# A change to a kernel

A Trainium2 kernel in raw Bass. Each change is traced through the code before it is run; then its result is given, and at the end why.

## The inputs

From the reference program:

~~~python
kernel_name = 'mk_cond_resid_d2_seqx_r2_091e92'
~~~

The reference program's inputs, by name, type and shape:

~~~text
x: float32 [8, 512, 2048]
itok_B_4_50: int32 [8]
itok_B_0_7: int32 [8]
L0_cond_A: float32 [64, 2048, 16]
L0_cond_B: float32 [64, 16, 2048]
L1_cond_W: float32 [2048, 2048]
L1_cond_Wr: float32 [8, 2048]
L1_cond_A: float32 [8, 16, 2048]
L1_cond_B: float32 [8, 2048, 16]
~~~

## The kernel

This version passes the check below. Parts that the changes do not touch are left out, as marked.

~~~python
import concourse.bass as bass
from concourse import mybir
from contextlib import ExitStack
class Count:
    def __init__(self, sem, per, start=0, step=1):
        self.sem, self.per, self.start, self.step = sem, per, start, step
    def after(self, batch, n):
        return (batch * self.per + (self.start + n)) * self.step
def adapted_moe_lora_kernel(nc, x, adapter_ids, language_ids, A0, B0, W, Wr, A, Bm, out):
    f32, f32r, i32, u32 = mybir.dt.float32, mybir.dt.float32r, mybir.dt.int32, mybir.dt.uint32
    ALU = mybir.AluOpType
    ACT = mybir.ActivationFunctionType
    P = 128
    NB, T, D = x.shape
    NAD, _, R = A0.shape
    E = Wr.shape[0]
    LANG_BIAS, SCALING = 5.0, 2.0
    KT = D // P
    TT = T // P
    CW = 512
    NC = D // CW
    OJ = CW // P
    ER = E * R
    NAUX = ER + E
    AW = NAUX + R
    LOW = 256
    PPC = KT + 1
    PIECES = NC * PPC
    RING = 4
    AHEAD = RING - 1
    PAIRS = NC * KT // 2
    WBUF = 4
    XQ = 4
    NXQ = KT // XQ
    assert NB * R == P and ER == P and PIECES % RING == 0 and PAIRS % WBUF == 0 and TT == OJ == 4
    wt_scr = nc.dram_tensor("wt_scr", (NC, KT // 2, P, 2, CW), f32, kind="Internal").ap()
    g_scr = nc.dram_tensor("g_scr", (2, P, D + NAUX), f32, kind="Internal").ap()
    ctx = ExitStack()
    with ctx:
        def sem(name):
            return ctx.enter_context(nc.semaphore(name))
        def sb(name, shape, dt, c=ctx):
            return c.enter_context(nc.sbuf_tensor(name, shape, dt))
        ident = sb("ident", [P, P], f32)
        iota = sb("iota", [P, E], f32)
        bias = sb("bias", [P, NB, E], f32)
        awb = sb("awb", [P, KT, 2, AW], f32r)
        b0t = sb("b0t", [P, KT, P], f32)
        bt = sb("bt", [P, D], f32)
        xst = [sb(f"xst{i}", [P, TT, XQ * P], f32) for i in range(2)]
        w32 = [sb(f"w32_{i}", [P, 2, CW], f32) for i in range(WBUF)]
        wst = sb("wst", [P, RING, CW], f32)
        a0n = wst[:, :, :].rearrange("p a n -> p (a n)").rearrange("p (k n) -> p k n", k=KT)
        d_a0 = sem("d_a0")
        d_x = [sem(f"d_x{i}") for i in range(2)]
        d_raw = [sem(f"d_raw{i}") for i in range(WBUF)]
        x_in = [Count(s, NXQ // 2, step=16) for s in d_x]
        x_v = x.rearrange("b (t p) n -> b p t n", p=P)
        raw_v = W.rearrange("(c j p) (m n) -> c m p j n", c=NC, p=P, n=2 * P)
        def raw_load(e, b, n):
            if n >= WBUF:
                e.wait_ge(c_wt, 2 * (n - WBUF) + 2)
            c, m = divmod(n, KT // 2)
            e.dma_start(raw(n), raw_v[c, m]).then_inc(d_raw[n % WBUF], 16)
        def raw(n):
            return w32[n % WBUF][:, :, :].rearrange("p a n -> p (a n)").rearrange("p (j n) -> p j n", j=OJ)
        s1 = ExitStack()
        with s1:
            an = sb("an", [P, D], f32, s1)
            wrn = sb("wrn", [E, D], f32, s1)
            b0n = sb("b0n", [P, D], f32, s1)
            bn = sb("bn", [P, E, KT, R], f32, s1)
            bnj = sb("bnj", [P, KT, ER], f32, s1)
            ids = sb("ids", [1, NB], i32, s1)
            lid = sb("lid", [P, NB], i32, s1)
            lidf = sb("lidf", [P, NB], f32, s1)
            ioi = sb("ioi", [P, E], i32, s1)
            xp = [s1.enter_context(nc.psum_tensor(f"xp{i}", [P, CW], f32)) for i in range(2)]
            bp = [s1.enter_context(nc.psum_tensor(f"bp{i}", [P, CW], f32)) for i in range(2)]
            d_ids, d_lid, d_a, d_b0, d_bn = (sem(n) for n in ("d_ids", "d_lid", "d_a", "d_b0", "d_bn"))
            c_pool, c_xp, c_xd, c_bp, c_ba, c_b0, c_lang = (
                sem(n) for n in ("c_pool", "c_xp", "c_xd", "c_bp", "c_ba", "c_b0", "c_lang"))
            with nc.Block() as block:
                @block.gpsimd
                def _(e):
                    e.memset(ident[:, :], 0.0).then_inc(c_pool, 1)
                    e.iota(ioi[:, :], pattern=[[1, E]], base=0, channel_multiplier=0).then_inc(c_pool, 1)
                    e.wait_ge(c_pool, 2)
                    e.affine_select(out=ident[:, :], in_=ident[:, :], compare_op=ALU.not_equal, fill=1.0, base=0,
                                    pattern=[[-1, P]], channel_multiplier=1).then_inc(c_pool, 1)
                    e.tensor_copy(iota[:, :], ioi[:, :]).then_inc(c_pool, 1)
                    e.wait_ge(d_bn, 16)
                    for m in range(E):
                        e.tensor_copy(bnj[:, :, m * R:(m + 1) * R], bn[:, m, :, :]).then_inc(c_pool, 1)
                @block.sync
                def _(e):
                    e.dma_start(bn[:, :, :, :], Bm.rearrange("e (p j) r -> p e j r", p=P)).then_inc(d_bn, 16)
                    e.dma_start(an[:, :], A.rearrange("e r d -> (e r) d")).then_inc(d_a, 16)
                    e.dma_start(wrn[:, :], Wr).then_inc(d_a, 16)
                    e.wait_ge(d_a, 32)
                    for q in range(2):
                        e.dma_start(xst[q][:, :, :], x_v[0, :, :, q * XQ * P:(q + 1) * XQ * P]).then_inc(d_x[q], 16)
                    for n in range(WBUF):
                        raw_load(e, 0, n)
                @block.scalar
                def _(e):
                    e.dma_start(ids[:, :], adapter_ids.rearrange("(a n) -> a n", a=1)).then_inc(d_ids, 16)
                    e.dma_start(lid[:, :], language_ids.rearrange("(a n) -> a n", a=1).to_broadcast([P, NB]))\
                     .then_inc(d_lid, 16)
                    e.wait_ge(d_ids, 16)
                    adapter = [e.value_load(ids[0:1, b:b + 1], min_val=0, max_val=NAD - 1) for b in range(NB)]
                    for b, a in enumerate(adapter):
                        e.dma_start(b0n[b * R:(b + 1) * R, :], B0[bass.ds(a, 1), :, :].rearrange("a r d -> (a r) d"))\
                         .then_inc(d_b0, 16)
                    for b, a in enumerate(adapter):
                        e.dma_start(a0n[:, :, b * R:(b + 1) * R],
                                    A0[bass.ds(a, 1), :, :].rearrange("a (k p) r -> p (a k) r", p=P))\
                         .then_inc(d_a0, 16)
                    bt_v = bt[:, :].rearrange("c (p j) -> c j p", j=KT)
                    for q in range(KT // 4):
                        e.wait_ge(c_bp, q + 1)
                        e.copy(bt_v[:, 4 * q:4 * q + 4, :],
                               bp[q % 2][:, :].rearrange("c (j p) -> c j p", j=4)).then_inc(c_ba, 1)
                    for k in range(KT):
                        e.wait_ge(c_xp, k + 1)
                        e.copy(awb[:, k, 0, 0:NAUX], xp[k % 2][:, 0:NAUX])
                        e.copy(b0t[:, k, :], xp[k % 2][:, NAUX:NAUX + P]).then_inc(c_b0, 1)
                    e.wait_ge(c_b0, KT)
                    e.copy(awb[:, :, 0, NAUX:AW], b0t[:, :, 0:R]).then_inc(c_b0, 1)
                @block.vector
                def _(e):
                    e.wait_ge(c_pool, 4)
                    e.wait_ge(d_lid, 16)
                    e.tensor_copy(lidf[:, :], lid[:, :]).then_inc(c_lang, 1)
                    e.wait_ge(c_lang, 1)
                    e.tensor_tensor(out=bias[:, :, :], in0=iota[:, :].unsqueeze(1).to_broadcast([P, NB, E]),
                                    in1=lidf[:, :].unsqueeze(2).to_broadcast([P, NB, E]), op=ALU.is_equal)\
                     .then_inc(c_lang, 1)
                    e.wait_ge(c_lang, 2)
                    e.tensor_scalar(bias[:, :, :], bias[:, :, :], LANG_BIAS, None, ALU.mult).then_inc(c_lang, 1)
                    for k in range(KT):
                        e.wait_ge(c_b0, k + 1)
                        e.tensor_tensor(out=awb[:, k, 1, 0:NAUX], in0=xp[k % 2][:, 0:NAUX],
                                        in1=awb[:, k, 0, 0:NAUX].bitcast(f32), op=ALU.subtract).then_inc(c_xd, 1)
                    e.wait_ge(c_b0, KT + 1)
                    e.tensor_tensor(out=awb[:, :, 1, NAUX:AW], in0=b0t[:, :, 0:R],
                                    in1=awb[:, :, 0, NAUX:AW].bitcast(f32), op=ALU.subtract).then_inc(c_xd, 1)
                @block.tensor
                def _(e):
                    e.wait_ge(c_pool, 4 + E)
                    for q in range(KT // 4):
                        if q >= 2:
                            e.wait_ge(c_ba, q - 1)
                        for j in range(4):
                            last = e.transpose(bp[q % 2][:, j * P:(j + 1) * P], bnj[:, 4 * q + j, :], ident[:, :])
                        last.then_inc(c_bp, 1)
                    e.wait_ge(d_a, 32)
                    e.wait_ge(d_b0, 16 * NB)
                    for k in range(KT):
                        if k >= 2:
                            e.wait_ge(c_xd, k - 1)
                        cols = slice(k * P, (k + 1) * P)
                        e.transpose(xp[k % 2][:, 0:ER], an[:, cols], ident[:, :])
                        e.transpose(xp[k % 2][:, ER:NAUX], wrn[:, cols], ident[0:E, 0:E])
                        e.transpose(xp[k % 2][:, NAUX:NAUX + P], b0n[:, cols], ident[:, :]).then_inc(c_xp, 1)
        xh = sb("xh", [P, KT, T], f32r)
        xl = sb("xl", [P, KT, T], f32r)
        a0h = sb("a0h", [P, KT, P], f32r)
        a0l = sb("a0l", [P, KT, P], f32r)
        gs = sb("gs", [P, 2, CW], f32r)
        gx = sb("gx", [P, 2, NAUX], f32)
        wh = sb("wh", [P, RING, CW], f32r)
        wl = sb("wl", [P, RING, CW], f32r)
        g48 = sb("g48", [P, D + NAUX], f32r)
        st48 = sb("st48", [P, TT, P], f32)
        bxt = sb("bxt", [P, T], f32r)
        aux = sb("aux", [P, TT, AW], f32)
        auxl = sb("auxl", [P, TT, AW], f32)
        lg = sb("lg", [P, TT, E], f32)
        mx = sb("mx", [P, TT, E], f32)
        ix = sb("ix", [P, TT, E], u32)
        ixf = sb("ixf", [P, TT, 2], f32)
        df = sb("df", [P, TT], f32)
        ex = sb("ex", [P, TT], f32)
        den = sb("den", [P, TT], f32)
        rec = sb("rec", [P, TT], f32)
        wt2 = sb("wt2", [P, TT, 2], f32)
        oh = sb("oh", [P, TT, 2, E], f32)
        ohw = sb("ohw", [P, TT, 2, E], f32)
        gate = sb("gate", [P, TT, E], f32)
        hg = auxl[:, :, 0:ER]
        hgh = sb("hgh", [P, T], f32r)
        hgl = sb("hgl", [P, T], f32r)
        ost = [sb(f"ost{t}", [P, CW], f32) for t in range(TT)]
        acc = [ctx.enter_context(nc.psum_tensor(f"acc{t}", [P, CW], f32)) for t in range(TT)]
        pa = ctx.enter_context(nc.psum_tensor("pa", [P, TT, CW], f32))
        GB, WB, XB = 1, 2, 3
        c_wt, c_diag, c_wc, c_a0, c_gx, c_gm, c_gh, c_gl, d_gs, d_g48 = (
            sem(n) for n in ("c_wt", "c_diag", "c_wc", "c_a0", "c_gx", "c_gm", "c_gh", "c_gl", "d_gs", "d_g48"))
        d_wst = [sem(f"d_wst{i}") for i in range(2)]
        s_w = [sem(f"s_w{i}") for i in range(WBUF)]
        s_o = [sem(f"s_o{t}") for t in range(TT)]
        s_g = sem("s_g")
        s_z = sem("s_z")
        w_in = [Count(s, PAIRS // WBUF, -(PAIRS // WBUF), step=16) for s in s_w]
        o_out = [Count(s, NC, 1, step=16) for s in s_o]
        g_in = Count(s_g, 3, -3, step=16)
        made_hi = Count(sem("s_wh"), PIECES)
        made_lo = Count(sem("s_wl"), PIECES)
        used = Count(sem("s_pe"), PIECES, AHEAD + 1)
        summed = Count(sem("s_acc"), NC * TT)
        ev_act = Count(sem("s_eva"), NC * TT // 2, 2)
        ev_dve = Count(sem("s_evd"), NC * TT // 2, 2)
        x_tp = Count(sem("s_tp"), KT)
        x_hi = Count(sem("s_xh"), KT)
        x_lo = Count(sem("s_xl"), KT)
        aux_pe = Count(sem("s_aux"), 4)
        aux_act = Count(sem("s_axa"), 6)
        aux_dve = Count(sem("s_axd"), 13 + 2 * TT)
        b0_act = Count(sem("s_b0a"), 1)
        b0_dve = Count(sem("s_b0d"), 1, 1)
        def chunk_tile(c, t):
            return TT // 2 * c + t // 2 + 1
        class Steps:
            def __init__(self):
                self.queues = {n: [] for n in ("pe", "act", "dve", "sp")}
            def add(self, engine, step, *args):
                self.queues[engine].append((step, args))
            def run(self, engine, e, b):
                for step, args in self.queues[engine]:
                    step(e, b, *args)
        G_ROWS = ((0, 0), (R, 0), (2 * R, 1))
        def first(b):
            return isinstance(b, int) and b == 0
        def x_bank(b, k):
            return WB if first(b) and k % 2 == 0 else XB
        def x_load(e, b, q):
            if q >= 2 or not first(b):
                e.wait_ge(x_tp.sem, x_tp.after(b, (q - 1) * XQ))
            e.dma_start(xst[q % 2][:, :, :],
                        x_v[bass.ds(b, 1), :, :, q * XQ * P:(q + 1) * XQ * P].rearrange("a p t n -> p (a t) n"))\
             .then_inc(x_in[q % 2].sem, 16)
        def x_transpose(e, b, k):
            q = k // XQ
            if k % XQ == 0:
                e.wait_ge(x_in[q % 2].sem, x_in[q % 2].after(b, q // 2 + 1))
            ahead = 2 if first(b) else 1
            if k >= ahead or not first(b):
                e.wait_ge(x_lo.sem, x_lo.after(b, k + 1 - ahead))
            for t in range(TT):
                last = e.transpose(pa[:, x_bank(b, k), t * P:(t + 1) * P], xst[q % 2][:, t, k % XQ * P:(k % XQ + 1) * P],
                                   ident[:, :])
            last.then_inc(x_tp.sem, 1)
        def x_split_hi(e, b, k):
            e.wait_ge(x_tp.sem, x_tp.after(b, k + 1))
            e.copy(xh[:, k, :], pa[:, x_bank(b, k), :]).then_inc(x_hi.sem, 1)
        def x_split_lo(e, b, k):
            e.wait_ge(x_hi.sem, x_hi.after(b, k + 1))
            e.tensor_tensor(out=xl[:, k, :], in0=pa[:, x_bank(b, k), :], in1=xh[:, k, :].bitcast(f32),
                            op=ALU.subtract).then_inc(x_lo.sem, 1)
        def x_block(s, k, shift):
            for engine, step in (("pe", x_transpose), ("act", x_split_hi), ("dve", x_split_lo)):
                s.add(engine, lambda e, b, k, step=step: step(e, b + shift, k), k)
        def w_load(e, b, n):
            c, kk = divmod(n % PAIRS, KT // 2)
            gone = n - WBUF
            if first(b):
                e.wait_ge(c_wt, 2 * gone + 2)
                e.wait_ge(d_wst[n % 2], 16 * (n % PAIRS // 2 + 1))
            else:
                pieces = gone // (KT // 2) * PPC + gone % (KT // 2) * 2 + 2
                e.wait_ge(made_lo.sem, made_lo.after(b, pieces))
            e.dma_start(w32[n % WBUF][:, :, :], wt_scr[c, kk]).then_inc(w_in[n % WBUF].sem, 16)
        def w_source(b, c, k):
            if k == KT:
                return bt[:, c * CW:(c + 1) * CW]
            return wst[:, k % RING, :] if first(b) else w32[k // 2 % WBUF][:, k % 2, :]
        def w_split_hi(e, b, c, k):
            i = c * PPC + k
            if k < KT and first(b):
                e.wait_ge(c_wc, c * KT + k + 1)
            elif k < KT and k % 2 == 0:
                n = c * KT // 2 + k // 2
                e.wait_ge(w_in[n % WBUF].sem, w_in[n % WBUF].after(b, n // WBUF + 1))
            e.wait_ge(used.sem, used.after(b, i + 1 - RING))
            e.copy(wh[:, i % RING, :], w_source(b, c, k)).then_inc(made_hi.sem, 1)
        def w_split_lo(e, b, c, k):
            i = c * PPC + k
            e.wait_ge(made_hi.sem, made_hi.after(b, i + 1))
            e.tensor_tensor(out=wl[:, i % RING, :], in0=w_source(b, c, k), in1=wh[:, i % RING, :].bitcast(f32),
                            op=ALU.subtract).then_inc(made_lo.sem, 1)
        def add_identity(e, b, c, k):
            j, n = k - OJ * c, (c * KT + k) // 2
            if 0 <= j < OJ:
                e.wait_ge(d_raw[n % WBUF], 16 * (n // WBUF + 1))
                block = raw(n)[:, j, k % 2 * P:(k % 2 + 1) * P]
                e.tensor_tensor(out=block, in0=block, in1=ident[:, :], op=ALU.add).then_inc(c_diag, 1)
        def w_transpose(e, b, c, k):
            w, n = c * KT + k, (c * KT + k) // 2
            if k % 2 == 0:
                e.wait_ge(d_raw[n % WBUF], 16 * (n // WBUF + 1))
            if 0 <= k - OJ * c < OJ:
                e.wait_ge(c_diag, k + 1)
            if w == RING:
                e.wait_ge(aux_dve.sem, aux_dve.after(b, 1))
            if w:
                e.wait_ge(c_wc, w)
            else:
                e.wait_ge(x_lo.sem, x_lo.after(0, KT))
            for j in range(OJ):
                last = e.transpose(pa[:, WB, j * P:(j + 1) * P], raw(n)[:, j, k % 2 * P:(k % 2 + 1) * P], ident[:, :])
            last.then_inc(c_wt, 1)
        def w_copy(e, b, c, k):
            w = c * KT + k
            e.wait_ge(c_wt, w + 1)
            if w >= RING:
                e.wait_ge(d_wst[w // 2 % 2], 16 * (w // 4))
                e.wait_ge(made_lo.sem, (w - RING) // KT * PPC + (w - RING) % KT + 1)
            else:
                e.wait_ge(c_a0, 2)
            e.copy(wst[:, k % RING, :], pa[:, WB, :]).then_inc(c_wc, 1)
        def w_store(e, b, n):
            c, m = divmod(n, KT // 2)
            e.wait_ge(c_wc, 2 * n + 2)
            e.dma_start(wt_scr[c, m], wst[:, n % 2 * 2:n % 2 * 2 + 2, :]).then_inc(d_wst[n % 2], 16)
        def a0_hi(e, b):
            e.wait_ge(d_a0, 16 * NB)
            e.copy(a0h[:, :, :], a0n).then_inc(c_a0, 1)
        def a0_lo(e, b):
            e.wait_ge(c_a0, 1)
            e.tensor_tensor(out=a0l[:, :, :], in0=a0n, in1=a0h[:, :, :].bitcast(f32), op=ALU.subtract)\
             .then_inc(c_a0, 1)
        def g_aux(e, b):
            e.wait_ge(c_a0, 2)
            for k in range(KT):
                for s, w in enumerate((a0h, a0l)):
                    last = e.matmul(pa[:, GB, 0:2 * AW], w[:, k, :], awb[:, k, :, :].rearrange("p s n -> p (s n)"),
                                    start=k + s == 0, stop=k == KT - 1 and s == 1)
            last.then_inc(c_gm, 1)
        def g_aux_lo(e, b):
            e.wait_ge(c_gm, 1)
            e.copy(gx[:, 1, :], pa[:, GB, AW:AW + NAUX]).then_inc(c_gx, 1)
        def g_aux_sum(e, b):
            e.wait_ge(c_gx, 1)
            e.tensor_tensor(out=gx[:, 0, :], in0=pa[:, GB, 0:NAUX], in1=gx[:, 1, :], op=ALU.add).then_inc(c_gx, 1)
        def g_products(e, b, c, k):
            i = c * PPC + k
            if k == 0:
                e.wait_ge(c_gl, c + 1)
            e.wait_ge(made_lo.sem, made_lo.after(b, i + 1))
            s = i % RING
            e.matmul(pa[:, GB, :], a0h[:, k, :], wh[:, s, :], start=k == 0, stop=False)
            e.matmul(pa[:, GB, :], a0h[:, k, :], wl[:, s, :], start=False, stop=False)
            last = e.matmul(pa[:, GB, :], a0l[:, k, :], wh[:, s, :], start=False, stop=k == KT - 1)
            if k == KT - 1:
                last.then_inc(c_gm, 1)
        def g_round(r):
            return (pa[:, GB, :], CW, (r - 1) * CW) if r else (gx[:, 0, :], NAUX, D)
        def g_hi(e, b, r):
            source, n, _ = g_round(r)
            e.wait_ge(c_gm, r + 1) if r else e.wait_ge(c_gx, 2)
            if r:
                e.wait_ge(d_gs, 32 * r)
                e.wait_ge(d_g48, 48 * r)
            e.copy(gs[:, 0, 0:n], source).then_inc(c_gh, 1)
        def g_lo(e, b, r):
            source, n, _ = g_round(r)
            e.wait_ge(c_gh, r + 1)
            e.tensor_tensor(out=gs[:, 1, 0:n], in0=source, in1=gs[:, 0, 0:n].bitcast(f32), op=ALU.subtract)\
             .then_inc(c_gl, 1)
        def g_out(e, b, r):
            _, n, at = g_round(r)
            e.wait_ge(c_gl, r + 1)
            for row, part in G_ROWS:
                e.dma_start(g48[row:row + R, at:at + n].bitcast(f32), gs[0:R, part, 0:n].bitcast(f32))\
                 .then_inc(d_g48, 16)
            for part in range(2):
                e.dma_start(g_scr[part, :, at:at + n], gs[:, part, 0:n].bitcast(f32)).then_inc(d_gs, 16)
        def scratch_done(e, b):
            e.wait_ge(d_gs, 32 * (NC + 1))
            for s in d_wst:
                e.wait_ge(s, 16 * PAIRS // 2)
        def three_products(e, o, h, l, s, start):
            e.matmul(o, h, wh[:, s, :], start=start, stop=False)
            e.matmul(o, h, wl[:, s, :], start=False, stop=False)
            return e.matmul(o, l, wh[:, s, :], start=False, stop=False)
        def products(e, b, c, k):
            i = c * PPC + k
            if first(b) and k < KT:
                g_products(e, b, c, k)
            e.wait_ge(made_lo.sem, made_lo.after(b, i + 1))
            if k == KT and c == 0:
                e.wait_ge(aux_dve.sem, aux_dve.after(b, aux_dve.per))
            for t in range(TT):
                toks = slice(t * P, (t + 1) * P)
                if k == 0:
                    ev = (ev_dve, ev_act)[t % 2]
                    e.wait_ge(ev.sem, ev.after(b, chunk_tile(c - 1, t)))
                if k < KT:
                    last = three_products(e, acc[t][:, :], xh[:, k, toks], xl[:, k, toks], i % RING, k == 0)
                else:
                    last = three_products(e, acc[t][:, :], hgh[:, toks], hgl[:, toks], i % RING, False)
                if t == TT - 1:
                    last.then_inc(used.sem, 1)
                if k == KT:
                    if first(b) and t == 0:
                        e.wait_ge(d_g48, 48 * (c + 2))
                    e.matmul(acc[t][:, :], bxt[:, toks], g48[:, c * CW:(c + 1) * CW], start=False, stop=True)\
                     .then_inc(summed.sem, 1)
        def evacuate(e, b, c, t):
            e.wait_ge(summed.sem, summed.after(b, c * TT + t + 1))
            e.wait_ge(o_out[t].sem, o_out[t].after(b, c))
            if t % 2:
                e.copy(ost[t][:, :], acc[t][:, :]).then_inc(ev_act.sem, 1)
            else:
                e.tensor_copy(ost[t][:, :], acc[t][:, :]).then_inc(ev_dve.sem, 1)
        def store(e, b, c, t):
            ev = (ev_dve, ev_act)[t % 2]
            e.wait_ge(ev.sem, ev.after(b, chunk_tile(c, t)))
            e.dma_start(out[bass.ds(b, 1), t * P:(t + 1) * P, c * CW:(c + 1) * CW].rearrange("a p n -> p (a n)"),
                        ost[t][:, :]).then_inc(o_out[t].sem, 16)
        def g_load(e, b):
            e.wait_ge(summed.sem, summed.after(b, 0))
            for row, part in G_ROWS:
                e.dma_start(g48[row:row + R, :].bitcast(f32), g_scr[part, bass.ds(b * R, R), :]).then_inc(s_g, 16)
        def aux_sums(e, b):
            e.wait_ge(b0_dve.sem, b0_dve.after(b, 0))
            for t in range(TT):
                toks = slice(t * P, (t + 1) * P)
                if first(b) and t == GB:
                    e.wait_ge(c_gx, 2)
                if first(b) and t == WB:
                    e.wait_ge(c_wc, RING)
                for k in range(KT):
                    if t == 0:
                        e.wait_ge(x_lo.sem, x_lo.after(b, k + 1))
                    passes = [(xh, 2 * AW), (xl, LOW)]
                    for m, (w, n) in enumerate(passes if k < KT - 1 else passes[::-1]):
                        last = e.matmul(pa[:, t, 0:n], w[:, k, toks],
                                        awb[:, k, :, :].rearrange("p s n -> p (s n)")[:, 0:n],
                                        start=k + m == 0, stop=k == KT - 1 and m == 1)
            last.then_inc(aux_pe.sem, 1)
        def wait_aux(e, b, pe=0, act=0, dve=0):
            for count, n in ((aux_pe, pe), (aux_act, act), (aux_dve, dve)):
                if n:
                    e.wait_ge(count.sem, count.after(b, n))
        def act_1(e, b):
            wait_aux(e, b, pe=1)
            e.copy(auxl[:, :, :], pa[:, :, AW:2 * AW]).then_inc(aux_act.sem, 1)
        def dve_1(e, b):
            wait_aux(e, b, act=1)
            e.tensor_tensor(out=aux[:, :, :], in0=pa[:, :, 0:AW], in1=auxl[:, :, :], op=ALU.add)\
             .then_inc(aux_dve.sem, 1)
        def act_2(e, b):
            wait_aux(e, b, dve=1)
            e.copy(st48[:, :, 0:R].bitcast(f32r), aux[:, :, NAUX:AW]).then_inc(aux_act.sem, 1)
            e.copy(st48[:, :, 2 * R:3 * R].bitcast(f32r), aux[:, :, NAUX:AW]).then_inc(aux_act.sem, 1)
        def dve_2(e, b):
            wait_aux(e, b, act=2)
            e.tensor_tensor(out=st48[:, :, R:2 * R], in0=aux[:, :, NAUX:AW], in1=st48[:, :, 0:R], op=ALU.subtract)\
             .then_inc(aux_dve.sem, 1)
        def pe_2(e, b):
            wait_aux(e, b, act=3, dve=2)
            for t in range(TT):
                last = e.transpose(pa[:, 0, t * P:(t + 1) * P], st48[:, t, :], ident[:, :])
            last.then_inc(aux_pe.sem, 1)
        def act_3(e, b):
            wait_aux(e, b, pe=2)
            e.copy(bxt[:, :], pa[:, 0, :]).then_inc(aux_act.sem, 1)
        def pe_3(e, b):
            wait_aux(e, b, act=4)
            if first(b):
                e.wait_ge(d_g48, 48)
            else:
                e.wait_ge(s_g, g_in.after(b, 3))
            for t in range(TT):
                last = e.matmul(pa[:, t // 2 * XB, t % 2 * NAUX:(t % 2 + 1) * NAUX], bxt[:, t * P:(t + 1) * P], g48[:, D:D + NAUX], start=True, stop=True)
            last.then_inc(aux_pe.sem, 1)
# ... lines 479 to 497 left out
        def act_4(e, b):
            wait_aux(e, b, dve=6 + TT)
            e.activation(ex[:, :], df[:, :], ACT.Exp).then_inc(aux_act.sem, 1)
# ... lines 501 to 530 left out
        def pe_4(e, b):
            wait_aux(e, b, dve=N5)
            for t in range(TT):
                last = e.transpose(pa[:, 0, t * P:(t + 1) * P], hg[:, t, :], ident[:, :])
            last.then_inc(aux_pe.sem, 1)
        def act_5(e, b):
            wait_aux(e, b, pe=4)
            e.copy(hgh[:, :], pa[:, 0, :]).then_inc(aux_act.sem, 1)
        def dve_6(e, b):
            wait_aux(e, b, act=6)
            e.tensor_tensor(out=hgl[:, :], in0=pa[:, 0, :], in1=hgh[:, :].bitcast(f32), op=ALU.subtract)\
             .then_inc(aux_dve.sem, 1)
        aux_dve.per = N5 + 1
        def next_b0_hi(e, b):
            wait_aux(e, b, pe=1)
            e.copy(awb[:, :, 0, NAUX:AW], b0t[:, :, bass.ds((b + 1) * R, R)]).then_inc(b0_act.sem, 1)
        def next_b0_lo(e, b):
            e.wait_ge(b0_act.sem, b0_act.after(b, 1))
            e.tensor_tensor(out=awb[:, :, 1, NAUX:AW], in0=b0t[:, :, bass.ds((b + 1) * R, R)],
                            in1=awb[:, :, 0, NAUX:AW].bitcast(f32), op=ALU.subtract).then_inc(b0_dve.sem, 1)
        AUX_AT = {1: (("pe", pe_2), ("act", act_3)),
# ... lines 552 to 556 left out
        def make(s, i):
            if i < PIECES and pieces[i][1] < KT:
                c, k = pieces[i]
                s.add("pe", w_transpose, c, k)
                s.add("act", w_copy, c, k)
                if k % 2:
                    n = (c * KT + k) // 2
                    if n + WBUF < PAIRS:
                        s.add("sp", raw_load, n + WBUF)
                    s.add("sp", w_store, n)
        def split(s, i, zero, more):
            if i < PIECES:
                c, k = pieces[i]
                s.add("act", w_split_hi, c, k)
                s.add("dve", w_split_lo, c, k)
                n = (c * KT + k) // 2
                if k < KT and k % 2 and (n + WBUF >= PAIRS if zero else more or n + WBUF < PAIRS):
                    s.add("sp", w_load, n + WBUF)
        def batch(zero=False, more=True):
            s = Steps()
            if zero:
                for i in range(RING):
                    make(s, i)
                s.add("pe", g_aux)
                for engine, step in (("act", g_aux_lo), ("dve", g_aux_sum)):
                    s.add(engine, step)
                for engine, step in (("act", g_hi), ("dve", g_lo), ("sp", g_out)):
                    s.add(engine, step, 0)
            for i in range(AHEAD):
                split(s, i, zero, more)
            s.add("pe", aux_sums)
            for engine, step in (("act", act_1), ("dve", dve_1), ("act", act_2), ("dve", dve_2)):
                s.add(engine, step)
            for i, (c, k) in enumerate(pieces):
                if zero:
                    make(s, i + RING)
                    if i + RING + 2 < PIECES and pieces[i + RING + 2][1] < KT:
                        s.add("dve", add_identity, *pieces[i + RING + 2])
                split(s, i + AHEAD, zero, more)
                s.add("pe", products, c, k)
                if zero and k == KT - 1:
                    for engine, step in (("act", g_hi), ("dve", g_lo), ("sp", g_out)):
                        s.add(engine, step, c + 1)
                if c == 0:
                    for engine, step in AUX_AT.get(k, ()):
                        s.add(engine, step)
                if more and c == 1 and k == 0:
                    s.add("act", next_b0_hi)
                    s.add("dve", next_b0_lo)
                    for q in range(2):
                        s.add("act", lambda e, b, q: x_load(e, b + 1, q), q)
                if more and c == NC - 1 and k < KT:
                    x_block(s, k, 1)
                    if k % XQ == XQ - 1 and k // XQ + 2 < NXQ:
                        s.add("act", lambda e, b, q: x_load(e, b + 1, q), k // XQ + 2)
                if k == KT:
                    for t in range(TT):
                        s.add(("dve", "act")[t % 2], evacuate, c, t)
                    for t in range(TT):
                        s.add("sp", store, c, t)
            if zero:
                s.add("sp", scratch_done)
            if more:
                s.add("sp", lambda e, b: g_load(e, b + 1))
            return s
        start = Steps()
        for k in range(KT):
            x_block(start, k, 0)
            if k % XQ == XQ - 1 and k // XQ + 2 < NXQ:
                start.add("act", x_load, k // XQ + 2)
            if k == KT // 2:
                start.add("act", a0_hi)
                start.add("dve", a0_lo)
        for k in range(RING + 2):
            start.add("dve", add_identity, 0, k)
        zeroth, body, final = batch(zero=True), batch(), batch(more=False)
        def run(engine, e):
            start.run(engine, e, 0)
            zeroth.run(engine, e, 0)
            with e.Fori(1, NB - 1) as b:
                body.run(engine, e, b)
            final.run(engine, e, NB - 1)
        def begin(e, *counts):
            for count in counts:
                e.sem_inc(count.sem, count.start * count.step)
        with nc.Block() as block:
            @block.gpsimd
            def _(e):
                e.memset(g48[:, :].bitcast(f32), 0.0).then_inc(s_z, 1)
                e.memset(st48[:, :, :], 0.0).then_inc(s_z, 1)
            @block.sync
            def _(e):
                e.wait_ge(s_z, 2)
                begin(e, *o_out)
                run("sp", e)
                for t in range(TT):
                    e.wait_ge(o_out[t].sem, o_out[t].after(NB, 0))
            @block.scalar
            def _(e):
                e.wait_ge(s_z, 2)
                begin(e, ev_act)
                run("act", e)
            @block.vector
            def _(e):
                e.wait_ge(s_z, 2)
                begin(e, ev_dve, b0_dve)
                run("dve", e)
            @block.tensor
            def _(e):
                e.wait_ge(s_z, 2)
                begin(e, used)
                run("pe", e)
_INS = ["x", "itok_B_4_50", "itok_B_0_7", "L0_cond_A", "L0_cond_B", "L1_cond_W", "L1_cond_Wr", "L1_cond_A", "L1_cond_B"]
_OUTS = [((8, 512, 2048), "float32")]
def kernel(**inputs):
# ... lines 672 to 676 left out
    arrays, args = {}, []
    for name in _INS:
        a = _np.ascontiguousarray(inputs[name])
        arrays[f"in_{name}_dram"] = a
        args.append(nc.dram_tensor(f"in_{name}_dram", a.shape, _mybir.dt.from_np(a.dtype), kind="ExternalInput").ap())
    for i, (shape, dtype) in enumerate(_OUTS):
        dt = _mybir.dt.from_np(_np.dtype(dtype))
        args.append(nc.dram_tensor(f"out_{i}_dram", shape, dt, kind="ExternalOutput").ap())
# ... lines 685 to 688 left out
~~~

## The check

Each version is built for the chip and then run in the instruction-level simulator with its race detector on. The run must end, and the outputs must be finite and agree with the reference within bounds. A version can fail by a data race, a semaphore race, a deadlock, NaN or inf, wrong values, a read of memory that it has not written, or a refusal by the build. The simulator fills memory that was never written with NaN and refuses most reads of bytes that still belong to an earlier tile.

## Change 1, to the kernel above

~~~diff
--- before.py
+++ after.py
@@ -64,22 +64,104 @@
             e.dma_start(raw(n), raw_v[c, m]).then_inc(d_raw[n % WBUF], 16)
         def raw(n):
             return w32[n % WBUF][:, :, :].rearrange("p a n -> p (a n)").rearrange("p (j n) -> p j n", j=OJ)
+        pa = ctx.enter_context(nc.psum_tensor("pa", [P, TT, CW], f32))
+        GB, WB, XB = 1, 2, 3
+        xh = sb("xh", [P, KT, T], f32r)
+        xl = sb("xl", [P, KT, T], f32r)
+        ost = sb("ost", [P, TT, CW], f32)
+        x_tp = Count(sem("s_tp"), KT)
+        x_hi = Count(sem("s_xh"), KT)
+        x_lo = Count(sem("s_xl"), KT)
+        d_bn = sem("d_bn")
+        bn = ost[:, :, :].rearrange("p t n -> p (t n)").rearrange("p (j n) -> p j n", j=KT)
+        class Steps:
+            def __init__(self):
+                self.queues = {n: [] for n in ("pe", "act", "dve", "sp")}
+            def add(self, engine, step, *args):
+                self.queues[engine].append((step, args))
+            def run(self, engine, e, b):
+                for step, args in self.queues[engine]:
+                    step(e, b, *args)
+        G_ROWS = ((0, 0), (R, 0), (2 * R, 1))
+        def first(b):
+            return isinstance(b, int) and b == 0
+        def x_bank(b, k):
+            return WB if first(b) and k % 2 == 0 else XB
+        def x_load(e, b, q):
+            if q >= 2 or not first(b):
+                e.wait_ge(x_tp.sem, x_tp.after(b, (q - 1) * XQ))
+            e.dma_start(xst[q % 2][:, :, :],
+                        x_v[bass.ds(b, 1), :, :, q * XQ * P:(q + 1) * XQ * P].rearrange("a p t n -> p (a t) n"))\
+             .then_inc(x_in[q % 2].sem, 16)
+        def x_transpose(e, b, k):
+            q = k // XQ
+            if k % XQ == 0:
+                e.wait_ge(x_in[q % 2].sem, x_in[q % 2].after(b, q // 2 + 1))
+            ahead = 2 if first(b) else 1
+            if k >= ahead or not first(b):
+                e.wait_ge(x_lo.sem, x_lo.after(b, k + 1 - ahead))
+            for t in range(TT):
+                last = e.transpose(pa[:, x_bank(b, k), t * P:(t + 1) * P], xst[q % 2][:, t, k % XQ * P:(k % XQ + 1) * P],
+                                   ident[:, :])
+            last.then_inc(x_tp.sem, 1)
+        def x_split_hi(e, b, k):
+            e.wait_ge(x_tp.sem, x_tp.after(b, k + 1))
+            e.copy(xh[:, k, :], pa[:, x_bank(b, k), :]).then_inc(x_hi.sem, 1)
+        def x_split_lo(e, b, k):
+            e.wait_ge(x_hi.sem, x_hi.after(b, k + 1))
+            e.tensor_tensor(out=xl[:, k, :], in0=pa[:, x_bank(b, k), :], in1=xh[:, k, :].bitcast(f32),
+                            op=ALU.subtract).then_inc(x_lo.sem, 1)
+        def x_block(s, k, shift):
+            for engine, step in (("pe", x_transpose), ("act", x_split_hi), ("dve", x_split_lo)):
+                s.add(engine, lambda e, b, k, step=step: step(e, b + shift, k), k)
         s1 = ExitStack()
         with s1:
             an = sb("an", [P, D], f32, s1)
             wrn = sb("wrn", [E, D], f32, s1)
             b0n = sb("b0n", [P, D], f32, s1)
-            bn = sb("bn", [P, E, KT, R], f32, s1)
-            bnj = sb("bnj", [P, KT, ER], f32, s1)
             ids = sb("ids", [1, NB], i32, s1)
             lid = sb("lid", [P, NB], i32, s1)
             lidf = sb("lidf", [P, NB], f32, s1)
             ioi = sb("ioi", [P, E], i32, s1)
             xp = [s1.enter_context(nc.psum_tensor(f"xp{i}", [P, CW], f32)) for i in range(2)]
-            bp = [s1.enter_context(nc.psum_tensor(f"bp{i}", [P, CW], f32)) for i in range(2)]
-            d_ids, d_lid, d_a, d_b0, d_bn = (sem(n) for n in ("d_ids", "d_lid", "d_a", "d_b0", "d_bn"))
-            c_pool, c_xp, c_xd, c_bp, c_ba, c_b0, c_lang = (
-                sem(n) for n in ("c_pool", "c_xp", "c_xd", "c_bp", "c_ba", "c_b0", "c_lang"))
+            d_ids, d_lid, d_a, d_b0 = (sem(n) for n in ("d_ids", "d_lid", "d_a", "d_b0"))
+            c_pool, c_xp, c_xd, c_b0, c_lang = (sem(n) for n in ("c_pool", "c_xp", "c_xd", "c_b0", "c_lang"))
+            def w_small_transpose(e, b, k):
+                if k == 0:
+                    e.wait_ge(d_a, 32)
+                    e.wait_ge(d_b0, 16 * NB)
+                if k >= 2:
+                    e.wait_ge(c_xd, k - 1)
+                cols = slice(k * P, (k + 1) * P)
+                e.transpose(xp[k % 2][:, 0:ER], an[:, cols], ident[:, :])
+                e.transpose(xp[k % 2][:, ER:NAUX], wrn[:, cols], ident[0:E, 0:E])
+                e.transpose(xp[k % 2][:, NAUX:NAUX + P], b0n[:, cols], ident[:, :]).then_inc(c_xp, 1)
+            def w_small_hi(e, b, k):
+                e.wait_ge(c_xp, k + 1)
+                e.copy(awb[:, k, 0, 0:NAUX], xp[k % 2][:, 0:NAUX])
+                e.copy(b0t[:, k, :], xp[k % 2][:, NAUX:NAUX + P]).then_inc(c_b0, 1)
+            def w_small_lo(e, b, k):
+                e.wait_ge(c_b0, k + 1)
+                e.tensor_tensor(out=awb[:, k, 1, 0:NAUX], in0=xp[k % 2][:, 0:NAUX],
+                                in1=awb[:, k, 0, 0:NAUX].bitcast(f32), op=ALU.subtract).then_inc(c_xd, 1)
+            def small_block(s, k):
+                for engine, step in (("pe", w_small_transpose), ("act", w_small_hi), ("dve", w_small_lo)):
+                    s.add(engine, step, k)
+            def a0_load(e, b):
+                for b, a in enumerate(adapter):
+                    e.dma_start(a0n[:, :, b * R:(b + 1) * R],
+                                A0[bass.ds(a, 1), :, :].rearrange("a (k p) r -> p (a k) r", p=P)).then_inc(d_a0, 16)
+            adapter = []
+            start = Steps()
+            for k in range(KT):
+                if k >= KT // 2:
+                    small_block(start, 2 * k - KT)
+                    small_block(start, 2 * k - KT + 1)
+                x_block(start, k, 0)
+                if k % XQ == XQ - 1 and k // XQ + 2 < NXQ:
+                    start.add("act", x_load, k // XQ + 2)
+                if k == XQ * (NXQ - 2):
+                    start.add("act", a0_load)
             with nc.Block() as block:
                 @block.gpsimd
                 def _(e):
@@ -89,42 +171,29 @@
                     e.affine_select(out=ident[:, :], in_=ident[:, :], compare_op=ALU.not_equal, fill=1.0, base=0,
                                     pattern=[[-1, P]], channel_multiplier=1).then_inc(c_pool, 1)
                     e.tensor_copy(iota[:, :], ioi[:, :]).then_inc(c_pool, 1)
-                    e.wait_ge(d_bn, 16)
-                    for m in range(E):
-                        e.tensor_copy(bnj[:, :, m * R:(m + 1) * R], bn[:, m, :, :]).then_inc(c_pool, 1)
                 @block.sync
                 def _(e):
-                    e.dma_start(bn[:, :, :, :], Bm.rearrange("e (p j) r -> p e j r", p=P)).then_inc(d_bn, 16)
                     e.dma_start(an[:, :], A.rearrange("e r d -> (e r) d")).then_inc(d_a, 16)
                     e.dma_start(wrn[:, :], Wr).then_inc(d_a, 16)
-                    e.wait_ge(d_a, 32)
                     for q in range(2):
                         e.dma_start(xst[q][:, :, :], x_v[0, :, :, q * XQ * P:(q + 1) * XQ * P]).then_inc(d_x[q], 16)
                     for n in range(WBUF):
                         raw_load(e, 0, n)
+                    e.wait_ge(x_tp.sem, KT)
+                    for m in range(E):
+                        e.dma_start(bn[:, :, m * R:(m + 1) * R], Bm[m].rearrange("(p j) r -> p j r", p=P))\
+                         .then_inc(d_bn, 16)
                 @block.scalar
                 def _(e):
                     e.dma_start(ids[:, :], adapter_ids.rearrange("(a n) -> a n", a=1)).then_inc(d_ids, 16)
                     e.dma_start(lid[:, :], language_ids.rearrange("(a n) -> a n", a=1).to_broadcast([P, NB]))\
                      .then_inc(d_lid, 16)
                     e.wait_ge(d_ids, 16)
-                    adapter = [e.value_load(ids[0:1, b:b + 1], min_val=0, max_val=NAD - 1) for b in range(NB)]
+                    adapter.extend(e.value_load(ids[0:1, b:b + 1], min_val=0, max_val=NAD - 1) for b in range(NB))
                     for b, a in enumerate(adapter):
                         e.dma_start(b0n[b * R:(b + 1) * R, :], B0[bass.ds(a, 1), :, :].rearrange("a r d -> (a r) d"))\
                          .then_inc(d_b0, 16)
-                    for b, a in enumerate(adapter):
-                        e.dma_start(a0n[:, :, b * R:(b + 1) * R],
-                                    A0[bass.ds(a, 1), :, :].rearrange("a (k p) r -> p (a k) r", p=P))\
-                         .then_inc(d_a0, 16)
-                    bt_v = bt[:, :].rearrange("c (p j) -> c j p", j=KT)
-                    for q in range(KT // 4):
-                        e.wait_ge(c_bp, q + 1)
-                        e.copy(bt_v[:, 4 * q:4 * q + 4, :],
-                               bp[q % 2][:, :].rearrange("c (j p) -> c j p", j=4)).then_inc(c_ba, 1)
-                    for k in range(KT):
-                        e.wait_ge(c_xp, k + 1)
-                        e.copy(awb[:, k, 0, 0:NAUX], xp[k % 2][:, 0:NAUX])
-                        e.copy(b0t[:, k, :], xp[k % 2][:, NAUX:NAUX + P]).then_inc(c_b0, 1)
+                    start.run("act", e, 0)
                     e.wait_ge(c_b0, KT)
                     e.copy(awb[:, :, 0, NAUX:AW], b0t[:, :, 0:R]).then_inc(c_b0, 1)
                 @block.vector
@@ -138,33 +207,14 @@
                      .then_inc(c_lang, 1)
                     e.wait_ge(c_lang, 2)
                     e.tensor_scalar(bias[:, :, :], bias[:, :, :], LANG_BIAS, None, ALU.mult).then_inc(c_lang, 1)
-                    for k in range(KT):
-                        e.wait_ge(c_b0, k + 1)
-                        e.tensor_tensor(out=awb[:, k, 1, 0:NAUX], in0=xp[k % 2][:, 0:NAUX],
-                                        in1=awb[:, k, 0, 0:NAUX].bitcast(f32), op=ALU.subtract).then_inc(c_xd, 1)
+                    start.run("dve", e, 0)
                     e.wait_ge(c_b0, KT + 1)
                     e.tensor_tensor(out=awb[:, :, 1, NAUX:AW], in0=b0t[:, :, 0:R],
                                     in1=awb[:, :, 0, NAUX:AW].bitcast(f32), op=ALU.subtract).then_inc(c_xd, 1)
                 @block.tensor
                 def _(e):
-                    e.wait_ge(c_pool, 4 + E)
-                    for q in range(KT // 4):
-                        if q >= 2:
-                            e.wait_ge(c_ba, q - 1)
-                        for j in range(4):
-                            last = e.transpose(bp[q % 2][:, j * P:(j + 1) * P], bnj[:, 4 * q + j, :], ident[:, :])
-                        last.then_inc(c_bp, 1)
-                    e.wait_ge(d_a, 32)
-                    e.wait_ge(d_b0, 16 * NB)
-                    for k in range(KT):
-                        if k >= 2:
-                            e.wait_ge(c_xd, k - 1)
-                        cols = slice(k * P, (k + 1) * P)
-                        e.transpose(xp[k % 2][:, 0:ER], an[:, cols], ident[:, :])
-                        e.transpose(xp[k % 2][:, ER:NAUX], wrn[:, cols], ident[0:E, 0:E])
-                        e.transpose(xp[k % 2][:, NAUX:NAUX + P], b0n[:, cols], ident[:, :]).then_inc(c_xp, 1)
-        xh = sb("xh", [P, KT, T], f32r)
-        xl = sb("xl", [P, KT, T], f32r)
+                    e.wait_ge(c_pool, 3)
+                    start.run("pe", e, 0)
         a0h = sb("a0h", [P, KT, P], f32r)
         a0l = sb("a0l", [P, KT, P], f32r)
         gs = sb("gs", [P, 2, CW], f32r)
@@ -191,12 +241,10 @@
         hg = auxl[:, :, 0:ER]
         hgh = sb("hgh", [P, T], f32r)
         hgl = sb("hgl", [P, T], f32r)
-        ost = [sb(f"ost{t}", [P, CW], f32) for t in range(TT)]
         acc = [ctx.enter_context(nc.psum_tensor(f"acc{t}", [P, CW], f32)) for t in range(TT)]
-        pa = ctx.enter_context(nc.psum_tensor("pa", [P, TT, CW], f32))
-        GB, WB, XB = 1, 2, 3
         c_wt, c_diag, c_wc, c_a0, c_gx, c_gm, c_gh, c_gl, d_gs, d_g48 = (
             sem(n) for n in ("c_wt", "c_diag", "c_wc", "c_a0", "c_gx", "c_gm", "c_gh", "c_gl", "d_gs", "d_g48"))
+        c_bt = sem("c_bt")
         d_wst = [sem(f"d_wst{i}") for i in range(2)]
         s_w = [sem(f"s_w{i}") for i in range(WBUF)]
         s_o = [sem(f"s_o{t}") for t in range(TT)]
@@ -211,9 +259,6 @@
         summed = Count(sem("s_acc"), NC * TT)
         ev_act = Count(sem("s_eva"), NC * TT // 2, 2)
         ev_dve = Count(sem("s_evd"), NC * TT // 2, 2)
-        x_tp = Count(sem("s_tp"), KT)
-        x_hi = Count(sem("s_xh"), KT)
-        x_lo = Count(sem("s_xl"), KT)
         aux_pe = Count(sem("s_aux"), 4)
         aux_act = Count(sem("s_axa"), 6)
         aux_dve = Count(sem("s_axd"), 13 + 2 * TT)
@@ -221,46 +266,6 @@
         b0_dve = Count(sem("s_b0d"), 1, 1)
         def chunk_tile(c, t):
             return TT // 2 * c + t // 2 + 1
-        class Steps:
-            def __init__(self):
-                self.queues = {n: [] for n in ("pe", "act", "dve", "sp")}
-            def add(self, engine, step, *args):
-                self.queues[engine].append((step, args))
-            def run(self, engine, e, b):
-                for step, args in self.queues[engine]:
-                    step(e, b, *args)
-        G_ROWS = ((0, 0), (R, 0), (2 * R, 1))
-        def first(b):
-            return isinstance(b, int) and b == 0
-        def x_bank(b, k):
-            return WB if first(b) and k % 2 == 0 else XB
-        def x_load(e, b, q):
-            if q >= 2 or not first(b):
-                e.wait_ge(x_tp.sem, x_tp.after(b, (q - 1) * XQ))
-            e.dma_start(xst[q % 2][:, :, :],
-                        x_v[bass.ds(b, 1), :, :, q * XQ * P:(q + 1) * XQ * P].rearrange("a p t n -> p (a t) n"))\
-             .then_inc(x_in[q % 2].sem, 16)
-        def x_transpose(e, b, k):
-            q = k // XQ
-            if k % XQ == 0:
-                e.wait_ge(x_in[q % 2].sem, x_in[q % 2].after(b, q // 2 + 1))
-            ahead = 2 if first(b) else 1
-            if k >= ahead or not first(b):
-                e.wait_ge(x_lo.sem, x_lo.after(b, k + 1 - ahead))
-            for t in range(TT):
-                last = e.transpose(pa[:, x_bank(b, k), t * P:(t + 1) * P], xst[q % 2][:, t, k % XQ * P:(k % XQ + 1) * P],
-                                   ident[:, :])
-            last.then_inc(x_tp.sem, 1)
-        def x_split_hi(e, b, k):
-            e.wait_ge(x_tp.sem, x_tp.after(b, k + 1))
-            e.copy(xh[:, k, :], pa[:, x_bank(b, k), :]).then_inc(x_hi.sem, 1)
-        def x_split_lo(e, b, k):
-            e.wait_ge(x_hi.sem, x_hi.after(b, k + 1))
-            e.tensor_tensor(out=xl[:, k, :], in0=pa[:, x_bank(b, k), :], in1=xh[:, k, :].bitcast(f32),
-                            op=ALU.subtract).then_inc(x_lo.sem, 1)
-        def x_block(s, k, shift):
-            for engine, step in (("pe", x_transpose), ("act", x_split_hi), ("dve", x_split_lo)):
-                s.add(engine, lambda e, b, k, step=step: step(e, b + shift, k), k)
         def w_load(e, b, n):
             c, kk = divmod(n % PAIRS, KT // 2)
             gone = n - WBUF
@@ -279,6 +284,8 @@
             i = c * PPC + k
             if k < KT and first(b):
                 e.wait_ge(c_wc, c * KT + k + 1)
+            elif k == KT and first(b):
+                e.wait_ge(c_bt, KT // 2)
             elif k < KT and k % 2 == 0:
                 n = c * KT // 2 + k // 2
                 e.wait_ge(w_in[n % WBUF].sem, w_in[n % WBUF].after(b, n // WBUF + 1))
@@ -376,6 +383,18 @@
                  .then_inc(d_g48, 16)
             for part in range(2):
                 e.dma_start(g_scr[part, :, at:at + n], gs[:, part, 0:n].bitcast(f32)).then_inc(d_gs, 16)
+        def bt_transpose(e, b, q):
+            if q == 0:
+                e.wait_ge(d_bn, 16 * E)
+            else:
+                e.wait_ge(c_bt, 2 * q)
+            for j in range(4):
+                last = e.transpose(pa[:, XB, j * P:(j + 1) * P], bn[:, 4 * q + j, :], ident[:, :])
+            last.then_inc(c_bt, 1)
+        def bt_copy(e, b, q):
+            e.wait_ge(c_bt, 2 * q + 1)
+            e.copy(bt[:, :].rearrange("c (p j) -> c j p", j=KT)[:, 4 * q:4 * q + 4, :],
+                   pa[:, XB, :].rearrange("c (j p) -> c j p", j=4)).then_inc(c_bt, 1)
         def scratch_done(e, b):
             e.wait_ge(d_gs, 32 * (NC + 1))
             for s in d_wst:
@@ -386,8 +405,10 @@
             return e.matmul(o, l, wh[:, s, :], start=False, stop=False)
         def products(e, b, c, k):
             i = c * PPC + k
-            if first(b) and k < KT:
-                g_products(e, b, c, k)
+            if first(b) and k == 0:
+                g_products(e, b, c, 0)
+            if first(b) and k + 1 < KT:
+                g_products(e, b, c, k + 1)
             e.wait_ge(made_lo.sem, made_lo.after(b, i + 1))
             if k == KT and c == 0:
                 e.wait_ge(aux_dve.sem, aux_dve.after(b, aux_dve.per))
@@ -411,14 +432,14 @@
             e.wait_ge(summed.sem, summed.after(b, c * TT + t + 1))
             e.wait_ge(o_out[t].sem, o_out[t].after(b, c))
             if t % 2:
-                e.copy(ost[t][:, :], acc[t][:, :]).then_inc(ev_act.sem, 1)
+                e.copy(ost[:, t, :], acc[t][:, :]).then_inc(ev_act.sem, 1)
             else:
-                e.tensor_copy(ost[t][:, :], acc[t][:, :]).then_inc(ev_dve.sem, 1)
+                e.tensor_copy(ost[:, t, :], acc[t][:, :]).then_inc(ev_dve.sem, 1)
         def store(e, b, c, t):
             ev = (ev_dve, ev_act)[t % 2]
             e.wait_ge(ev.sem, ev.after(b, chunk_tile(c, t)))
             e.dma_start(out[bass.ds(b, 1), t * P:(t + 1) * P, c * CW:(c + 1) * CW].rearrange("a p n -> p (a n)"),
-                        ost[t][:, :]).then_inc(o_out[t].sem, 16)
+                        ost[:, t, :]).then_inc(o_out[t].sem, 16)
         def g_load(e, b):
             e.wait_ge(summed.sem, summed.after(b, 0))
             for row, part in G_ROWS:
@@ -594,7 +615,10 @@
                         s.add("dve", add_identity, *pieces[i + RING + 2])
                 split(s, i + AHEAD, zero, more)
                 s.add("pe", products, c, k)
-                if zero and k == KT - 1:
+                if zero and c == 0 and 10 <= k < 10 + KT // 4:
+                    s.add("pe", bt_transpose, k - 10)
+                    s.add("act", bt_copy, k - 10)
+                if zero and k == KT - 2:
                     for engine, step in (("act", g_hi), ("dve", g_lo), ("sp", g_out)):
                         s.add(engine, step, c + 1)
                 if c == 0:
@@ -620,13 +644,8 @@
                 s.add("sp", lambda e, b: g_load(e, b + 1))
             return s
         start = Steps()
-        for k in range(KT):
-            x_block(start, k, 0)
-            if k % XQ == XQ - 1 and k // XQ + 2 < NXQ:
-                start.add("act", x_load, k // XQ + 2)
-            if k == KT // 2:
-                start.add("act", a0_hi)
-                start.add("dve", a0_lo)
+        start.add("act", a0_hi)
+        start.add("dve", a0_lo)
         for k in range(RING + 2):
             start.add("dve", add_identity, 0, k)
         zeroth, body, final = batch(zero=True), batch(), batch(more=False)
@@ -658,12 +677,10 @@
                 run("act", e)
             @block.vector
             def _(e):
-                e.wait_ge(s_z, 2)
                 begin(e, ev_dve, b0_dve)
                 run("dve", e)
             @block.tensor
             def _(e):
-                e.wait_ge(s_z, 2)
                 begin(e, used)
                 run("pe", e)
 _INS = ["x", "itok_B_4_50", "itok_B_0_7", "L0_cond_A", "L0_cond_B", "L1_cond_W", "L1_cond_Wr", "L1_cond_A", "L1_cond_B"]
~~~

### Trace

1. The hunks in order.
- Moved before stage 1: `pa` (4 banks), `xh`, `xl`, `x_tp`/`x_hi`/`x_lo`, `Steps` and the x steps. `ost` becomes one [P, TT, CW] tensor, and `bn` becomes a view of it.
- Stage 1 loses `bn`, `bnj`, `bp`, `c_bp` and `c_ba`. It gains `small_block`, `a0_load` and a first `start` that runs x blocks with small blocks.
- Pool loses its copies. SP loses `wait_ge(d_a, 32)` and gains 8 loads of `Bm` into `bn` after `x_tp` reaches KT. PE waits `c_pool` 3.
- `c_bt` is new. `w_split_hi` waits `c_bt` KT//2 at k == KT. `bt_transpose`/`bt_copy` on bank XB are new.
- `g_products` runs one piece earlier, and `g_hi`/`g_lo`/`g_out` move to k == KT-2.
- `evacuate`/`store` index `ost[:, t, :]`.
- `batch` adds the bt steps at c == 0, 10 <= k < 10 + KT//4. The second `start` shrinks.
- DVE and PE lose `wait_ge(s_z, 2)`.

2. Constants. The output is (8, 512, 2048), so NB=8, T=512, D=2048, KT=16, TT=4, NC=4, R=16, E=8, NAUX=136, AW=152, PPC=17, PIECES=68, RING=4, AHEAD=3, XQ=4, NXQ=4.

3. Space. The persistent tiles before `xh` sum to 512+32+256+19456+8192+8192+16384+16384+8192 = 77600 B. Adding `xh`/`xl` (65536) and `ost` (8192) gives 151328. The stage 1 tiles `an`, `wrn`, `b0n` add 24576 plus small ones, near 176000.
In stage 2, 151328 grows by a0h/a0l 16384, gs 4096, gx 1088, wh/wl 16384, g48 8736, st48 2048, bxt 2048, aux/auxl 4864, lg/mx/ix 384, ixf to gate 768 and hgh/hgl 4096, which makes 212224. The usable size is about 208 KiB = 212992 by the Trainium skill's page "SBUF — State Buffer". It fits, with the same tile set as before. PSUM holds 4+2 banks in stage 1 and 4+4 later.

4. Is `ident` complete for the PE at `c_pool` 3? The Pool increments are memset, iota, `affine_select`, `tensor_copy`. An instruction completes only when all eight cores have finished it, and each core takes instructions in order, so the fourth cannot complete before the third. Value 3 means that `affine_select` is done.

5. Stage 1 x path. `x_load(…, 2)` is queued after k=3 and waits `x_tp` 4. The first transpose of q=0 waited `x_in[0]` 16, and q=2 waits 32. At k=8 `a0_load` runs on ACT. `adapter.extend` ran earlier in the same scalar function, so the list is filled. `small_block` at k=8 adds 0 and 1, and at k=15 adds 14 and 15. PE waits `c_xd` k-1 before it reuses `xp[k % 2]`, and ACT/DVE follow through `c_xp`/`c_b0`. No cycle is there: each x or small step waits only on steps queued earlier. SP's removed `d_a` wait is still made by PE at small k=0.

6. `bn` loads. Each writes bn[:, :, 16m:16m+16] from Bm[m] viewed (p j) r. Eight loads raise `d_bn` to 128, and `bt_transpose` q=0 waits `16 * E` = 128. The old layout `bnj[:, j, m*R…]` is the same data. A later overwrite by `evacuate` waits `summed`, which PE raises after the bt transposes. That closes the alias.

7. Removed `s_z` waits. PE reads `st48` in `pe_2` behind `act=3`, and ACT waited `s_z`. DVE writes `st48` behind `act=2`. `g48` is read behind `d_g48` 48, whose DMAs SP issued after `s_z`. All are ordered transitively.

8. Bank XB. `pe_3` also writes bank 3 and its reader is left out, as are most `AUX_AT` entries. Whether that read is ordered before `bt_transpose(0)` cannot be settled here. Among the bt steps, PE waits `c_bt` 2q and ACT waits 2q+1, an alternating chain.

9. `g_products` ahead. At products k=0 it runs pieces 0 and 1; at k=14 it runs 15. It waits `made_lo` i+1 of its own piece. Piece i+1 was split at iteration i-2 and needs `used` to cover piece i-3 only, so the ring does not block. `g_hi` at k=14 follows the last g product, which increments `c_gm`.

10. The new wait in `w_split_hi`. Its line is `elif k == KT and first(b): e.wait_ge(c_bt, KT // 2)`, so the value is 8. Who reaches 8? `bt_transpose` raises by 1 and `bt_copy` by 1, for q = 0..3. The values after each pair are 2, 4, 6, 8, so 8 comes only from `bt_copy(3)`, an ACT step.

11. Where are both on the ACT queue? In `batch(zero=True)` each iteration does `make(s, i + RING)`, then `split(s, i + AHEAD, zero, more)`, then `products`, then the bt steps.
- i=10: split(13), `bt_copy` 0
- i=11: split(14), `bt_copy` 1
- i=12: split(15), `bt_copy` 2
- i=13: split(16), then `bt_copy` 3

The line defining `pieces` is left out, but `i = c * PPC + k` is used for the ring and counts with `enumerate(pieces)`, so piece 16 is (0, 16), k == KT. Thus `w_split_hi(0, 16)` is queued on ACT before `bt_copy(3)`.

12. Can anything else lift `c_bt` to 8? After `bt_copy(2)` it is 6. PE's `bt_transpose(3)` waits `2 * q` = 6 and makes it 7. PE gets there: products 13 and g product 14 need `made_lo` 14 and 15, both from splits queued at i≤11. So `c_bt` stops at 7. ACT waits for 8, and the only instruction that gives it sits behind that wait on its own in-order queue. `first(b)` is true, since `zeroth.run(engine, e, 0)` passes the integer 0.

13. Consequence. DVE's `w_split_lo` for piece 16 waits `made_hi` 17, which never comes, and PE then stalls at piece 16. This does not depend on timing.

14. Weighing. The unresolved order on bank 3 rests on unseen lines and is only possible. The self-wait on ACT at c=0, i=13 is certain on every schedule. The forecast is a deadlock: ACT waits for `c_bt` 8 while the counter stays at 7.

Verdict before the run: it deadlocks (chance of passing: 3 in 100).

### Result

The version deadlocked.

~~~text
DeadlockException: Deadlock detected!
simulate(): machine quiescent with 47 timeline(s) still parked — deadlock:
  core 0 I-1241: parked on SemWait { wait: SyncWait { sync_type: semaphore, id: 130, ant_name: Some("c_bt"), wait_mode: sem_ge_imm, wait_value: Some(8), wait_reg: None }, receive_overhead_ns: 4 }
  core 0 I-2486: parked on SemWait { wait: SyncWait { sync_type: semaphore, id: 143, ant_name: Some("s_wh"), wait_mode: sem_ge_imm, wait_value: Some(17), wait_reg: None }, receive_overhead_ns: 7 }
  core 0 I-3966: parked on SemWait { wait: SyncWait { sync_type: semaphore, id: 122, ant_name: Some("c_wc"), wait_mode: sem_ge_imm, wait_value: Some(18), wait_reg: None }, receive_overhead_ns: 29 }
[cut]
~~~

## Trying a fix

Step 11 of the trace found this fault. The first line shows ACT in `w_split_hi(0, 16)` waiting for `c_bt` 8, which only `bt_copy(3)`, queued behind it, supplies; `s_wh` 17 in the second line is piece 16 not made. `bt_copy(3)` must precede that split on ACT.

~~~diff
--- before.py
+++ after.py
@@ -614,9 +614,10 @@
                     if i + RING + 2 < PIECES and pieces[i + RING + 2][1] < KT:
                         s.add("dve", add_identity, *pieces[i + RING + 2])
+                if zero and c == 0 and 10 <= k < 10 + KT // 4:
+                    s.add("act", bt_copy, k - 10)
                 split(s, i + AHEAD, zero, more)
                 s.add("pe", products, c, k)
                 if zero and c == 0 and 10 <= k < 10 + KT // 4:
                     s.add("pe", bt_transpose, k - 10)
-                    s.add("act", bt_copy, k - 10)
                 if zero and k == KT - 2:
                     for engine, step in (("act", g_hi), ("dve", g_lo), ("sp", g_out)):
~~~

At i=13 ACT now holds `bt_copy(3)` before `w_split_hi(0, 16)`. PE reaches `bt_transpose(3)` after products 13 and g product 14, whose splits were queued by i=11, so no cycle arises and `c_bt` reaches 8. No space or count changes. PE keeps its place for the bank XB writes. The remaining risk is the left-out reader of `pe_3`'s results in that bank, likely on DVE and likely early enough to be covered by `made_lo` 12. Chance of passing: 80 in 100.

The patched version passed the check.

The run confirms that `c_bt` reaches 8 and the rest completes; it was not run on a chip. The patch cures the fault and keeps the whole change. It gives up some lead: the splits of pieces 13 to 16 now sit on ACT behind a `bt_copy` that waits for PE's `products` 10 to 13, one piece later than `used` asks. The forecast's reader of `pe_3`'s results was a guess at left-out lines.

## Why change 1 failed

The rule comes from the code: an engine's queue runs in order, so a wait must not need an increment queued behind it on the same engine. The kernel before the change filled `bt` in stage 1, before any `w_split_hi` was queued, and so had no such wait.

A chip would hang too: the Trainium skill's TensorE page gives ScalarE a strict FIFO queue, and the missing increment is in the program itself (not run).

The trace in hindsight. Steps 10 to 12 decided it, and they hold.

Step 13 is false in "PE then stalls at piece 16". At i=15, before `products` of piece 15, `make` adds `w_transpose` for w=18, which waits `c_wc` 18. The copy that gives 18 is queued on ACT at i=14, behind the stuck split. I-3966 fits this; the SP `w_store` for n=8 waits on the same value, so the message does not name the engine.

Step 8's doubt about bank 3 rested on left-out lines. The patched version leaves the bt steps of PE where they were and passed with the race detector on, but the lines that order the reader are not printed.

To carry over. When a change spreads setup work over a pipelined queue whose consumer is issued `AHEAD` pieces early, write out one engine's queue by iteration and check that the last producing step comes before the first wait for the full count.
